# A change to a kernel

A Trainium2 kernel in raw Bass. Each change is traced through the code before it is run; then its result is given, and at the end why.

## The inputs

From the reference program:

~~~python
kernel_name = 'mk_perceiver_d2_seqx_r4_e1a62c'
~~~

The reference program's inputs, by name, type and shape:

~~~text
x: float32 [32, 32, 512]
ctx_512: float32 [32, 257, 128]
L0_xattn_Wq: float32 [2048, 512]
L0_xattn_w_kc_q: float32 [16, 128, 384]
L0_xattn_w_kc_kv: float32 [16, 128, 128]
L0_xattn_W_qr: float32 [16, 384, 64]
L0_xattn_W_kr: float32 [16, 128, 64]
L0_xattn_Wo: float32 [512, 2048]
L0_attn_Wq: float32 [512, 512]
L0_attn_bq: float32 [512]
L0_attn_Wk: float32 [512, 64]
L0_attn_bk: float32 [64]
L0_attn_Wv: float32 [512, 64]
L0_attn_bv: float32 [64]
L0_attn_Wo: float32 [512, 512]
L0_attn_bo: float32 [512]
L0_ffn_SU_ug: float32 [512]
L0_ffn_SU_dp: float32 [2048]
L0_ffn_Wscale_ug: float32 [4096]
L0_ffn_Wscale_dp: float32 [512]
L0_ffn_W_up: float32 [2048, 512]
L0_ffn_W_gate: float32 [2048, 512]
L0_ffn_W_down: float32 [512, 2048]
L1_xattn_Wq: float32 [2048, 512]
L1_xattn_w_kc_q: float32 [16, 128, 384]
L1_xattn_w_kc_kv: float32 [16, 128, 128]
L1_xattn_W_qr: float32 [16, 384, 64]
L1_xattn_W_kr: float32 [16, 128, 64]
L1_xattn_Wo: float32 [512, 2048]
L1_attn_w_qkv: float32 [512, 1536]
L1_attn_w_out: float32 [512, 512]
L1_attn_q_gamma: float32 [32]
L1_attn_k_gamma: float32 [32]
L1_ffn_gate_weight: float32 [32, 512]
L1_ffn_gate_up_proj: float32 [32, 384, 512]
L1_ffn_down_proj: float32 [32, 512, 192]
L1_ffn_layer_alpha: float32 []
~~~

## The kernel

This version passes the check below. Parts that the changes do not touch are left out, as marked.

~~~python
from contextlib import ExitStack
import numpy as np
import concourse.bass as bass
from concourse import mybir
ALU = mybir.AluOpType
ACT = mybir.ActivationFunctionType
F32 = mybir.dt.float32
F32R = mybir.dt.float32r
U32 = mybir.dt.uint32
AX_X = mybir.AxisListType.X
P = 128
BANK = 512
B, S, D = 32, 32, 512
TOK = B * S
NT = TOK // P
BPT = P // S
KD = D // P
L, DC = 257, 128
LC = (L - 1) // P
XH, XK, DCQ, RR = 16, 128, 384, 64
QC = DCQ // P
AH, DH = 16, 32
# ... lines 23 to 26 left out
FC = INTER // P
NE, EI, TOPK, TAU = 32, 192, 8, 0.05
E2 = EI - P
NEG = -1e30
L0_PACK = {"wq": D, "kcq": QC * XK, "qr": QC * RR, "kr": DC}
L1_PACK = {"wq": KD * XK, "kcq": DCQ, "qr": DCQ + DCQ // 2, "kr": DC}
OUT_PACK = DC + D
OUT_HEADS = 4
SLOT = 2560
NSLOT = 3
def columns(pack):
    at, out = 0, {}
# ... lines 39 to 42 left out
class Engine:
    def __init__(self, sem):
        self.sem, self.count, self.steps = sem, 0, []
    def __call__(self, step, *after):
        self.count += 1
        self.steps.append((step, after, True))
        return (self.sem, self.count)
    def quiet(self, step, *after):
        self.steps.append((step, after, False))
    def now(self):
        return (self.sem, self.count)
    def emit(self, eng):
        reached = {}
        def wait(mark):
# ... lines 57 to 62 left out
            sem, value = mark
            if reached.get(id(sem), 0) < value:
                eng.wait_ge(sem, value)
                reached[id(sem)] = value
        for step, after, counted in self.steps:
# ... lines 68 to 70 left out
            if counted:
                ins.then_inc(self.sem, 1)
class Slot:
    def __init__(self, ap, sem=None):
        self.ap, self.sem, self.landed = ap, sem, 0
        self.marks, self.taken = [], False
    @property
    def free(self):
        return self.marks
    @free.setter
    def free(self, marks):
        self.marks, self.taken = marks, False
class Ring:
    def __init__(self, slots):
        self.slots, self.n = slots, 0
    def take(self):
        slot = self.slots[self.n % len(self.slots)]
        self.n += 1
        assert not slot.taken, "taken again before its readers are known"
        slot.taken = True
        return slot
def build_kernel(nc, d, out, last_phase=6):
    with ExitStack() as ctx:
        def sem(name):
            return ctx.enter_context(nc.semaphore(name))
        def keep(name, shape, dt=F32):
# ... lines 97 to 105 stand in the diff
            for q in compute:
                q.quiet(None, marks)
            return marks
        banks = ctx.enter_context(nc.psum_tensor("banks", [P, 8, BANK], F32))
        def psum(first, n=1):
            return banks[:, first:first + n, :].rearrange("p a n -> p (a n)")
        x = keep("x", [P, NT, D])
        xn = Ring([Slot(keep(f"xn{i}", [P, D])) for i in range(3)])
        stats = keep("stats", [P, NT, 6])
        moments = keep("moments", [P, NT, 2])
        rstd = keep("rstd", [P, NT])
        wring = Ring([Slot(keep(f"w{i}", [P, SLOT]), sem(f"s_w{i}")) for i in range(NSLOT)])
        ident = keep("ident", [P, P])
# ... lines 119 to 122 left out
        combine_rows = nc.dram_tensor("combine_rows", (NE, TOK), F32, kind="Internal").ap()
        const = Slot(None, sem("s_const"))
        xin = [Slot(None, sem(f"s_x{i}")) for i in range(NT)]
# ... lines 126 to 132 left out
        def load_weights(src, n):
            slot = wring.take()
            ready = dma(slot, slot.ap[:, 0:n], src[:, 0:n], list(slot.free))
            return slot, ready
# ... lines 137 to 144 left out
        def normalise_tile(i):
            buf = xn.take()
            return buf, dve(lambda e: e.tensor_scalar(buf.ap[:], x[:, i, :], moments[:, i, 0:1], rstd[:, i:i + 1],
                                                      ALU.subtract, ALU.mult), rstd_ready[i], list(buf.free))
        def turn_tile(i, normalised, sink):
            buf, ready = normalised
            bank = ln_banks.take()
            for k in range(KD):
                step = lambda e, k=k: e.transpose(bank.ap[:, k * P:(k + 1) * P], buf.ap[:, k * P:(k + 1) * P], ident[:])
# ... lines 154 to 161 left out
        def layernorm(sink):
            ready, ahead = [], [normalise_tile(0)]
            for i in range(NT):
                if i + 1 < NT:
                    ahead.append(normalise_tile(i + 1))
                ready.append(turn_tile(i, ahead[i], sink))
            return ready
        def split(dst, src, after, hi_engine=None, lo_engine=None):
            hi_engine, lo_engine = hi_engine or act, lo_engine or dve
            copy = (lambda e: e.copy(dst[0], src)) if hi_engine is act else (lambda e: e.tensor_copy(dst[0], src))
            hi = hi_engine(copy, after)
            lo = lo_engine(lambda e: e.tensor_tensor(dst[1], src, dst[0], ALU.subtract), hi, after)
            return [hi, lo]
        def split_sink(dst):
            return lambda i, src, after: split(tuple(v[:, :, i * P:(i + 1) * P] for v in dst), src, after)
        def parts(w, m):
            return [(w[0], m[0]), (w[0], m[1]), (w[1], m[0])]
        def cut(pair, *index):
            return tuple(v[index] for v in pair)
        def mm_group(out_ap, pairs, after=()):
# ... lines 182 to 187 left out
        def cross_attention(name, rope_q):
# ... lines 189 to 191 left out
            with ExitStack() as arena:
                def sb(n, shape, dt=F32):
                    return arena.enter_context(nc.sbuf_tensor(f"{name}_{n}", shape, dt))
                qT = sb("qT", [P, NT, XH, P])
                q_done = [[None, None] for _ in range(XH)]
                with ExitStack() as part:
# ... lines 198 to 211 left out
                    def fetch(h):
                        weights[h] = load_weights(d[f"{name}_heads"][h], width)
# ... lines 214 to 216 left out
                    if not rope_q:
# ... lines 218 to 245 left out
                        def project(h):
                            src, ready = MQ[h]
                            for t in range(TOK // BANK):
# ... lines 249 to 253 left out
                                copy = (lambda e, t=t, bank=bank: e.copy(q_cols(h, t), tiles(bank.ap))) if t else \
# ... lines 255 to 258 left out
                        for h in range(XH + 3):
                            if h < XH:
                                fetch(h)
                                fold_1(h)
                            if 0 <= h - 1 < XH:
                                fold_2(h - 1)
                            if 0 <= h - 2 < XH:
                                fold_3(h - 2)
                                weights[h - 2][0].free = [pe.now()]
                            if 0 <= h - 3 < XH:
                                project(h - 3)
                    else:
# ... lines 271 to 278 stand in the diff
                                       for i in range(2)])
                        WS = {}
                        def split_weights(h):
                            dst = wsplit.take()
                            WS[h] = (dst, split(cut(dst.ap, slice(None)), weights[h][0].ap[:, 0:KD * XK + DCQ],
                                                [weights[h][1], list(dst.free)], act, pool))
                        ybuf = Ring([Slot(sbp(f"y_{i}", [P, 2, BANK])) for i in range(4)])
                        U, QH, Y = {}, {}, {}
                        def fold_u(h):
                            dst = ubuf.take()
                            marks = []
                            for v in range(2):
                                bank = small.take()
                                for c in range(QC):
                                    at = c * P + v * (DCQ // 2)
# ... lines 294 to 308 left out
                        def widen(h, t, c):
                            bank, dst = wide.take(), ybuf.take()
                            src, ready = QH[h, t]
                            at = KD * XK + c * P
# ... lines 313 to 317 left out
                            marks = []
# ... lines 319 to 383 left out
                craw = Ring([Slot(sb(f"craw{i}", [P, 3, DC]), sem(f"s_{name}_c{i}")) for i in range(2)])
# ... lines 385 to 396 left out
                KV, KT, PR, PT = {}, {}, {}, {}
# ... lines 398 to 473 left out
                def values(b):
                    src, ready = PT[b]
                    v, _ = KV[b]
                    kt, _ = KT[b]
# ... lines 478 to 485 left out
                def output(i, part):
                    for h in range(4 * part, 4 * part + 4):
                        step = lambda e, h=h: e.matmul(o_bank.ap, qT[:, i, h, :], wn[:, h, :], start=h == 0, stop=h == XH - 1)
                        waits = (list(o_bank.free) if h == 0 else None, ctx_done[i * BPT + BPT - 1], wn_done)
                        if h < XH - 1:
                            pe.quiet(step, *waits)
                        else:
                            m = pe(step, *waits)
# ... lines 494 to 513 left out
        def self_attention(name, groups, normed):
            nonlocal ln_banks
            start = barrier()
            tpg = AT // groups
            kw = groups * P
            vw = groups * P if normed else groups * DH
            with ExitStack() as arena:
                def sb(n, shape, dt=F32):
# ... lines 522 to 536 stand in the diff
                else:
# ... lines 538 to 544 stand in the diff
                wv, wv_ready = load_weights(d[f"{name}_wv"], KD * vw)
                w_q, w_k, w_v = (tuple(sb(f"{key}_{v}", [P, KD, n], F32R) for v in ("hi", "lo"))
                                 for key, n in (("wq", D), ("wk", kw), ("wv", vw)))
# ... lines 548 to 554 stand in the diff
                banks_o = ln_banks = Ring([Slot(psum(7))])
                hT = Ring([Slot(tuple(sb(f"hT_{v}{i}", [P, KD, P], F32R) for v in ("hi", "lo"))) for i in range(3)])
                H = {}
                NORM = {}
                def turn_input(i):
                    dst = hT.take()
                    def sink(i, src, after):
                        b_major = tuple(v[:, :, :].rearrange("p k (b s) -> p k b s", s=S) for v in dst.ap)
                        return split(b_major, src.rearrange("p k (s b) -> p k b s", s=S), [after, list(dst.free)])
# ... lines 564 to 569 left out
                qn = Ring([Slot(sb(f"qn{i}", [P, D])) for i in range(3)])
# ... lines 571 to 573 left out
                pr = Ring([Slot(sb(f"pr{i}", [P, AH, S])) for i in range(2)])
                pTb = Ring([Slot(sb(f"pTb{i}", [P, AT, P])) for i in range(2)])
                oTb = Ring([Slot(sb(f"oTb{i}", [P, AT, P])) for i in range(2)])
                if normed:
                    sq, part_c, part_s = ([sb(f"{key}{w}", [P, *shape]) for w in range(2)]
                                          for key, shape in (("sq", (D,)), ("part_c", (AH, DH)), ("part_s", (AH, DH))))
                tiny = sb("tiny", [P, NT, 8, AH])
# ... lines 581 to 591 stand in the diff
                        m[w] = act(lambda e, w=w, src=src: e.activation(sq[w][:], src, ACT.Square), ready, sq_free[w])
                    for w in range(2):
                        m[w] = dve(lambda e, w=w: e.tensor_reduce(ss[w], heads(sq[w][:]), AX_X, ALU.add), m[w])
                        sq_free[w] = m[w]
# ... lines 596 to 601 stand in the diff
                            heads(dst.ap[:]), heads(src), rs[w].rearrange("p (h o) -> p h o", o=1).to_broadcast([P, AH, DH]),
                            ALU.mult), m[w], list(dst.free))
                    for w, (src, dst, _) in enumerate(todo):
                        cosd[w] = dve(lambda e, w=w, dst=dst: e.tensor_tensor(
                            part_c[w][:], heads(dst.ap[:]), across(cosg[:, w, :]), ALU.mult), read[w], table_done, part_free[w])
                        for lo, hi in ((0, hd), (hd, 0)):
                            sind[w] = pool(lambda e, w=w, dst=dst, lo=lo, hi=hi: e.tensor_tensor(
                                part_s[w][:, :, lo:lo + hd], heads(dst.ap[:])[:, :, hi:hi + hd],
                                across(sing[:, w, lo:lo + hd]), ALU.mult), read[w], table_done, part_free[w])
                    for w, (src, dst, _) in enumerate(todo):
                        out_[w] = dve(lambda e, w=w, dst=dst: e.tensor_tensor(heads(dst.ap[:]), part_c[w][:], part_s[w][:], ALU.add),
                                      cosd[w], sind[w])
                        part_free[w] = out_[w]
                    return read, out_
                sq_free, part_free = [None, None], [None, None]
                def project(i):
                    src, h_ready = H[i]
                    got = []
                    for which, (w_, n, ring, ready) in enumerate(
                            ((w_q, D, qn, w_ready[0]), (w_k, kw, kn, w_ready[1]), (w_v, vw, vn, w_ready[2]))):
                        bank, dst = banks_qkv.take(), ring.take()
                        m = mm_group(bank.ap[:, 0:n], [p for k in range(KD) for p in parts(
                            cut(src.ap, slice(None), k, slice(None)), cut(w_, slice(None), k, slice(None)))],
                                     (list(bank.free), ready, h_ready))
                        if not normed:
                            bv = bias[("bq", "bk", "bv")[which]]
                            done = dve(lambda e, bank=bank, dst=dst, n=n, bv=bv: e.tensor_tensor(
                                dst.ap[:], bank.ap[:, 0:n], bv[:], ALU.add), m, list(dst.free), table_done)
                        if not normed:
                            bank.free = [done]
                            (Q, K, V)[which][i] = (dst, done)
# ... lines 633 to 646 stand in the diff
                    for t in range(AT):
                        step = lambda e, t=t: e.transpose(bank.ap[:, t * P:(t + 1) * P], qsrc.ap[:, t * P:(t + 1) * P], ident[:])
                        m = pe(step, ready, list(bank.free))
                    qsrc.free = [m]
                    done = act(lambda e: e.copy(dst.ap[:].rearrange("p t n -> p (t n)"), bank.ap), m, list(dst.free))
                    bank.free = [done]
                    QT[i] = (dst, done)
                    ksrc, ready = K[i]
                    kbank, kdst = banks_t.take(), kbd.take()
                    for t in range(groups):
                        step = lambda e, t=t: e.transpose(kbank.ap[:, t * P:(t + 1) * P], ksrc.ap[:, t * P:(t + 1) * P], ident[:])
                        m = pe(step, ready, list(kbank.free))
                    ksrc.free = [m]
                    marks = []
                    for j in range(HPT):
                        rows = slice(j * DH, (j + 1) * DH)
                        o = kdst.ap[rows, :, :, j * S:(j + 1) * S]
                        s_ = kbank.ap[rows, 0:groups * P].rearrange("p (t b s) -> p t b s", t=groups, s=S)
# ... lines 665 to 672 left out
                    marks = []
                    for b in range(BPT):
                        for j in range(HPT):
                            o = vdst.ap[j * S:(j + 1) * S, b, :, j * DH:(j + 1) * DH]
                            s_ = vsrc.ap[b * S:(b + 1) * S, :].rearrange("p (t j d) -> p t j d", t=groups, d=DH)
                            s_ = s_[:, :, j if normed else 0, :]
# ... lines 679 to 705 left out
                def weigh(i):
                    dst, c4 = EX[i]
                    sm, rc = tiny[:, i, 5, :], tiny[:, i, 6, :]
                    bc = lambda ap: ap.rearrange("p (h o) -> p h o", o=1).to_broadcast([P, AH, S])
                    c5 = dve(lambda e: e.tensor_reduce(sm, dst.ap[:], AX_X, ALU.add), c4)
                    c6 = dve(lambda e: e.reciprocal(rc, sm), c5)
                    c7 = pool(lambda e: e.tensor_tensor(dst.ap[:], dst.ap[:], bc(rc), ALU.mult), c6)
                    PB[i] = (dst, c7)
# ... lines 714 to 724 left out
                def mix(i):
# ... lines 726 to 728 left out
                    for t in range(AT):
                        for b in range(BPT):
                            at = t * P + b * S
# ... lines 732 to 751 left out
                def run(stage, i):
                    if 0 <= i < NT:
                        stage(i)
# ... lines 755 to 759 left out
                for i in range(NT + 5):
                    run(project, i)
                    run(attend, i - 3)
                    run(mix, i - 5)
                    run(spread, i - 2)
                    run(turn_weights, i - 4)
                    run(turn_input, i + 1)
# ... lines 767 to 772 stand in the diff
            barrier()
            with ExitStack() as arena:
                def sb(n, shape, dt=F32):
                    return arena.enter_context(nc.sbuf_tensor(f"{name}_{n}", shape, dt))
                down = sb("down", [P, FC, D])
                z = sb("z", [P, FC, TOK])
                other = z[:, FC // 2:FC, :].rearrange("p a n -> p (a n)").rearrange("p (a n) -> p a n", a=FC)
# ... lines 780 to 782 left out
                ws_up = sb("ws_up", [P, FC])
                ws_gate = sb("ws_gate", [P, FC])
                ws_down = sb("ws_down", [P, D])
                su = sb("su", [P, FC])
                ugs = Ring([Slot(tuple(sb(f"ug_{v}{i}", [P, KD * P], F32R) for v in ("hi", "lo"))) for i in range(3)])
                sg = Ring([Slot(sb(f"sg{i}", [P, TOK])) for i in range(2)])
# ... lines 789 to 796 stand in the diff
                def scale_sink(i, src, after):
                    scale = su_ug[:].rearrange("p (k o) -> p k o", o=1).to_broadcast([P, KD, P])
                    return [dve(lambda e: e.tensor_tensor(hs[:, :, i * P:(i + 1) * P], src, scale, ALU.mult), after, tabs_ready)]
                got = []
                banks_d = Ring([Slot(psum(4)), Slot(psum(5))])
                for q in range(FC // 4):
                    slot, ready = load_weights(d["wdT"][q], 4 * D)
                    for a in range(4):
                        bank = banks_d.take()
                        m = mm_group(bank.ap, [(had[:, 1, :], slot.ap[:, a * D:(a + 1) * D])], (list(bank.free), ready, tabs_ready))
                        got.append(act(lambda e, n=4 * q + a, bank=bank: e.copy(down[:, n, :], bank.ap), m))
                        bank.free = [got[-1]]
                    slot.free = [m]
                ln_banks = Ring([Slot(psum(6)), Slot(psum(7))])
                h_ready = layernorm(scale_sink)
# ... lines 812 to 817 left out
                tmp = z[:, 0:2, :].rearrange("p a n -> p (a n)").rearrange("p (k n) -> p k n", k=KD)
                tmp2 = z[:, 2:4, :].rearrange("p a n -> p (a n)").rearrange("p (k n) -> p k n", k=KD)
                hx_ready = []
                banks_h = Ring([Slot(psum(i)) for i in range(4)])
                free = None
                for t in range(TOK // BANK):
                    cols_ = slice(t * BANK, (t + 1) * BANK)
                    got = []
                    for k in range(KD):
                        bank = banks_h.take()
                        m = mm_group(bank.ap, [(had[:, 0, :], hs[:, k, cols_])], (list(bank.free), h_ready, tabs_ready))
                        got.append(act(lambda e, k=k, bank=bank: e.copy(tmp[:, k, :], bank.ap), m, free))
# ... lines 830 to 836 stand in the diff
                for n, s_ in enumerate(pairs.slots):
                    s_.free = [[banks_h, banks_h, banks_d, ln_banks][n].slots[j + (2 if n == 1 else 0)].free for j in range(2)]
                    s_.free = [m for f in s_.free for m in f]
                stages = [(down[:], other, 1), (other, down[:], 2), (down[:], other, 4), (other, down[:], 8)]
                stage_marks = [got]
                def butterfly_steps():
                    for src, dst, stride in stages:
                        marks = []
                        before = stage_marks[-1]
                        for n, o in enumerate(butterfly_ops(src, dst, stride)):
                            marks.append((dve if n % 2 else pool)(lambda e, o=o: e.tensor_tensor(*o), before))
# ... lines 848 to 851 left out
                def split_up(n):
# ... lines 853 to 855 left out
                    slot, landed = uw["slot"]
                    at = ((a % 2) * 2 + u) * KD * P
                    w_ = ugs.take()
# ... lines 859 to 863 left out
                for a in range(FC):
                    gate, up = pairs.take(), pairs.take()
                    for u, unit in ((1, gate), (0, up)):
# ... lines 867 to 869 left out
                        w_, ready = uw[n]
# ... lines 871 to 883 left out
                    z1 = dve(lambda e, a=a, sgb=sgb, up=up: e.scalar_tensor_tensor(
# ... lines 885 to 894 left out
                for i in range(NT):
# ... lines 896 to 898 left out
                    buf = xn.take()
# ... lines 900 to 902 left out
                    buf.free = [f2]
                    x_written(i, f2)
        def experts(name):
            nonlocal ln_banks
            barrier()
            with ExitStack() as arena:
                def sb(n, shape, dt=F32):
                    return arena.enter_context(nc.sbuf_tensor(f"{name}_{n}", shape, dt))
                gate = sb("gate", [P, KD, NE])
                alpha = sb("alpha", [P, 1])
# ... lines 913 to 925 stand in the diff
                at = sb("at", [P, NT, TOPK], U32)
                atf = sb("atf", [P, NT, TOPK])
                rw = sb("rw", [P, NT, TOPK])
                act_ = sb("act_", [P, NT, TOPK])
                fb = sb("fb", [P, NT, TOPK])
# ... lines 931 to 941 stand in the diff
                                                                      tuple(v[:, k, :] for v in gates))],
                                 (h_ready, gate_ready))
                lg = bank.ap[:, 0:NT * NE].rearrange("p (i n) -> p i n", i=NT)
                chain(lambda e: e.tensor_reduce(one[:, 0, :], lg, AX_X, ALU.max), m)
                c1 = chain(lambda e: e.tensor_tensor(pb[:], lg, per_tile(one[:, 0, :], NE), ALU.subtract))
                c2 = act(lambda e: e.activation(pb[:], pb[:], ACT.Exp), c1)
                chain(lambda e: e.tensor_reduce(one[:, 1, :], pb[:], AX_X, ALU.add), c2)
                chain(lambda e: e.reciprocal(one[:, 2, :], one[:, 1, :]))
                chain(lambda e: e.tensor_tensor(pb[:], pb[:], per_tile(one[:, 2, :], NE), ALU.mult))
                for i in range(NT):
# ... lines 952 to 974 left out
                chain(lambda e: e.tensor_tensor(rw[:], rw[:], per_tile(one[:, 7, :], TOPK), ALU.mult))
                pick = sb("pick", [P, NT, NE])
                over_tiles = iota[:].rearrange("p (o n) -> p o n", o=1).to_broadcast([P, NT, NE])
                over_experts = lambda ap: ap.to_broadcast([P, NT, NE])
                for k in range(TOPK):
                    dst = pick if k else combine
                    chain(lambda e, k=k, dst=dst: e.tensor_tensor(dst[:], over_tiles, over_experts(atf[:, :, k:k + 1]), ALU.is_equal))
                    chain(lambda e, k=k, dst=dst: e.tensor_tensor(dst[:], dst[:], over_experts(rw[:, :, k:k + 1]), ALU.mult))
# ... lines 983 to 1028 stand in the diff
                            m = mm_group(unit.ap[:, t * BANK:(t + 1) * BANK],
                                         [p for k in range(KD) for p in parts(
                                             cut(w_.ap, slice(None), slice(k * 2 * EI + col, k * 2 * EI + col + P)),
# ... lines 1032 to 1068 stand in the diff
                            cut(z_.ap, slice(None), tok), cut(down.ap, slice(None), slice(n * D, (n + 1) * D)))]
                        m = mm_group(bank.ap, products, (list(bank.free), z1a[1], z1c[1], z2_ready, ready))
                        done = dve(lambda e, i=i, bank=bank: e.tensor_tensor(x[:, i, :], x[:, i, :], bank.ap, ALU.add),
# ... lines 1072 to 1091 stand in the diff
        phases = [lambda: cross_attention("L0x", False), lambda: self_attention("L0a", KVH, False),
                  lambda: hadamard_ffn("L0f"), lambda: cross_attention("L1x", True),
                  lambda: self_attention("L1a", AT, True), lambda: experts("L1f")]
        for phase in phases[:last_phase]:
            prior = [q.now() for q in compute]
            phase()
        stored = Slot(None, sem("s_stored"))
        for i in range(NT):
            end = dma(stored, out[i * P:(i + 1) * P, :], x[:, i, :], x_ready[i])
        sp.quiet(None, end)
        with nc.Block() as block:
            @block.sync
            def _(eng):
                sp.emit(eng)
            @block.tensor
            def _(eng):
                pe.emit(eng)
            @block.scalar
            def _(eng):
                act.emit(eng)
            @block.vector
            def _(eng):
                dve.emit(eng)
            @block.gpsimd
            def _(eng):
                pool.emit(eng)
def constants():
# ... lines 1119 to 1132 left out
    sp = sq[:, (j + DCQ // 2) % DCQ] * np.where(j < DCQ // 2, f(1), f(-1))
# ... lines 1134 to 1138 left out
    c["acos"] = np.tile(np.cos(fa).astype(f), (BPT, 1))
    c["asin"] = np.tile((np.sin(fa) * sa).astype(f), (BPT, 1))
    c["mask"] = np.tile(np.where(np.arange(S)[:, None] >= np.arange(S)[None, :], f(0), f(NEG)), (BPT, 1)).astype(f)
# ... lines 1142 to 1152 left out
    def padded(a, rows=P):
# ... lines 1154 to 1164 left out
        both = np.concatenate([i[g + "w_kc_kv"], wo_t], 2).reshape(XH // OUT_HEADS, OUT_HEADS, P, OUT_PACK)
# ... lines 1166 to 1196 left out
    for n, key in enumerate(("wq", "wk", "wv")):
        o[f"L1a_{key}"] = by_partition(qkv[:, n * D:(n + 1) * D])
    o["L1a_wo"] = by_partition(i[a + "w_out"])
    for key, g in (("gq", "q_gamma"), ("gk", "k_gamma")):
# ... lines 1201 to 1206 left out
    gu = i[a + "gate_up_proj"].transpose(0, 2, 1)
    dn = i[a + "down_proj"].transpose(0, 2, 1)
    experts = np.zeros((NE, P, SLOT), f)
# ... lines 1210 to 1215 left out
        at = KD * 2 * EI
# ... lines 1217 to 1236 left out
~~~

## The check

Each version is built for the chip and then run in the instruction-level simulator with its race detector on. The run must end, and the outputs must be finite and agree with the reference within bounds. A version can fail by a data race, a semaphore race, a deadlock, NaN or inf, wrong values, a read of memory that it has not written, or a refusal by the build. The simulator fills memory that was never written with NaN and refuses most reads of bytes that still belong to an earlier tile.

## Change 1, to the kernel above

~~~diff
--- before.py
+++ after.py
@@ -97,9 +97,9 @@
             return ctx.enter_context(nc.sbuf_tensor(name, shape, dt))
         pe, act, dve, pool, sp = (Engine(sem(f"s_{n}")) for n in ("pe", "act", "dve", "pool", "sp"))
         compute = (pe, act, dve, pool)
-        def dma(slot, dst, src, *after):
+        def dma(slot, dst, src, *after, queue=None):
             slot.landed += 16
-            sp.quiet(lambda e: e.dma_start(dst, src).then_inc(slot.sem, 16), *after)
+            (queue or sp).quiet(lambda e: e.dma_start(dst, src).then_inc(slot.sem, 16), *after)
             return (slot.sem, slot.landed)
         def barrier():
             marks = [q.now() for q in compute]
@@ -271,8 +271,8 @@
                         cosq = sbp("cosq", [P, QC, S])
                         sinq = sbp("sinq", [P, QC, S])
                         tabs = Slot(None, sem(f"s_{name}_tabs"))
-                        dma(tabs, cosq[:].rearrange("p a n -> p (a n)"), d["cosq"], prior)
-                        tabs_ready = dma(tabs, sinq[:].rearrange("p a n -> p (a n)"), d["sinq"], prior)
+                        dma(tabs, cosq[:].rearrange("p a n -> p (a n)"), d["cosq"], queue=act)
+                        tabs_ready = dma(tabs, sinq[:].rearrange("p a n -> p (a n)"), d["sinq"], queue=act)
                         ubuf = Ring([Slot(sbp(f"u_{i}", [P, 2, QC, DC])) for i in range(2)])
                         qh = Ring([Slot(tuple(sbp(f"qh_{v}{i}", [P, BANK], F32R) for v in ("hi", "lo"))) for i in range(2)])
                         wsplit = Ring([Slot(tuple(sbp(f"ws_{v}{i}", [P, KD * XK + DCQ], F32R) for v in ("hi", "lo")))
@@ -522,15 +522,15 @@
                     return arena.enter_context(nc.sbuf_tensor(f"{name}_{n}", shape, dt))
                 mask = sb("mask", [P, S])
                 tabs = Slot(None, sem(f"s_{name}_tabs"))
-                dma(tabs, mask[:], d["mask"], prior)
+                dma(tabs, mask[:], d["mask"], queue=act)
                 if normed:
                     cosg, sing = sb("cosg", [P, 2, DH]), sb("sing", [P, 2, DH])
                     gam = sb("gam", [P, 4, DH])
                     for n, g in enumerate(("gq", "gq_roll", "gk", "gk_roll")):
-                        dma(tabs, gam[:, n, :], d[g].to_broadcast([P, DH]), prior)
+                        dma(tabs, gam[:, n, :], d[g].to_broadcast([P, DH]), queue=act)
                     for n in range(2):
-                        dma(tabs, cosg[:, n, :], d["acos"], prior)
-                        tabs_ready = dma(tabs, sing[:, n, :], d["asin"], prior)
+                        dma(tabs, cosg[:, n, :], d["acos"], queue=act)
+                        tabs_ready = dma(tabs, sing[:, n, :], d["asin"], queue=act)
                     g1 = dve(lambda e: e.tensor_tensor(cosg[:], cosg[:], gam[:, 0::2, :], ALU.mult), tabs_ready)
                     g2 = dve(lambda e: e.tensor_tensor(sing[:], sing[:], gam[:, 1::2, :], ALU.mult), tabs_ready)
                     table_done = [g1, g2]
@@ -538,7 +538,7 @@
                     bias = {}
                     for key, n in (("bq", D), ("bk", kw), ("bv", vw), ("bo", D)):
                         bias[key] = sb(key, [P, n])
-                        tabs_ready = dma(tabs, bias[key][:], d[f"{name}_{key}"].to_broadcast([P, n]), prior)
+                        tabs_ready = dma(tabs, bias[key][:], d[f"{name}_{key}"].to_broadcast([P, n]), queue=act)
                     table_done = [tabs_ready]
                 wq, wq_ready = load_weights(d[f"{name}_wq"], KD * D)
                 wk, wk_ready = load_weights(d[f"{name}_wk"], KD * kw)
@@ -548,7 +548,7 @@
                 w_ready = []
                 for dst, slot, ready, n in ((w_q, wq, wq_ready, D), (w_k, wk, wk_ready, kw), (w_v, wv, wv_ready, vw)):
                     w_ready.append(split(cut(dst, slice(None)), slot.ap[:, 0:KD * n].rearrange("p (k n) -> p k n", k=KD),
-                                         [ready], act, pool))
+                                         [ready], act, pool if slot is wk else dve))
                     slot.free = w_ready[-1]
                 wo, wo_ready = load_weights(d[f"{name}_wo"], KD * D)
                 w_o = wo.ap[:, 0:KD * D].rearrange("p (k n) -> p k n", k=KD)
@@ -581,11 +581,9 @@
                 banks_qkv = Ring([Slot(psum(i)) for i in range(3)])
                 banks_t = Ring([Slot(psum(3)), Slot(psum(4))])
                 banks_a = Ring([Slot(psum(5)), Slot(psum(6))])
-                Q, K, V, QT, KB, VB, PB, OB, EX, PTB = ({} for _ in range(10))
-                def normalise(i, todo):
-                    heads = lambda ap: ap.rearrange("p (h d) -> p h d", d=DH)
-                    across = lambda ap: ap.rearrange("p (o d) -> p o d", o=1).to_broadcast([P, AH, ap.shape[-1]])
-                    hd = DH // 2
+                Q, K, V, QT, KB, VB, PB, OB, EX, PTB, PJ = ({} for _ in range(11))
+                heads = lambda ap: ap.rearrange("p (h d) -> p h d", d=DH)
+                def head_norms(i, todo):
                     ss, rs = ([tiny[:, i, 2 * w + n, :] for w in range(2)] for n in range(2))
                     m = {}
                     for w, (src, dst, ready) in enumerate(todo):
@@ -596,6 +594,11 @@
                     for w in range(2):
                         m[w] = dve(lambda e, w=w: e.tensor_scalar(ss[w], ss[w], 1.0 / DH, 1e-6, ALU.mult, ALU.add), m[w])
                         m[w] = pool(lambda e, w=w: e.tensor_tensor(rs[w], ss[w], power[:], ALU.pow), m[w])
+                    return m
+                def normalise(i, todo, m):
+                    across = lambda ap: ap.rearrange("p (o d) -> p o d", o=1).to_broadcast([P, AH, ap.shape[-1]])
+                    hd = DH // 2
+                    rs = [tiny[:, i, 2 * w + 1, :] for w in range(2)]
                     read, cosd, sind, out_ = {}, {}, {}, {}
                     for w, (src, dst, _) in enumerate(todo):
                         read[w] = dve(lambda e, w=w, src=src, dst=dst: e.tensor_tensor(
@@ -633,14 +636,19 @@
                         got.append((bank, dst, m))
                     src.free = [m]
                     if normed:
-                        read, done = normalise(i, [(bank.ap, dst, m) for bank, dst, m in got[:2]])
-                        for w in range(2):
-                            got[w][0].free = [read[w]]
-                            (Q, K)[w][i] = (got[w][1], done[w])
+                        todo = [(bank.ap, dst, m) for bank, dst, m in got[:2]]
+                        PJ[i] = (got, todo, head_norms(i, todo))
                         bank, dst, m = got[2]
                         done = act(lambda e: e.copy(dst.ap[:], bank.ap), m, list(dst.free))
                         bank.free = [done]
                         V[i] = (dst, done)
+                def finish_projection(i):
+                    if normed:
+                        got, todo, norms = PJ[i]
+                        read, done = normalise(i, todo, norms)
+                        for w in range(2):
+                            got[w][0].free = [read[w]]
+                            (Q, K)[w][i] = (got[w][1], done[w])
                 def spread(i):
                     qsrc, ready = Q[i]
                     bank, dst = banks_t.take(), qTb.take()
@@ -767,6 +775,7 @@
                     run(normalise_input, i + 2)
                     run(weigh, i - 3)
                     run(output, i - 5)
+                    run(finish_projection, i)
                 wo.free = [pe.now()]
         def hadamard_ffn(name):
             nonlocal ln_banks
@@ -789,8 +798,8 @@
                 tabs = Slot(None, sem(f"s_{name}_tabs"))
                 for dst, key in ((su_ug[:], "su_ug"), (had[:].rearrange("p a n -> p (a n)"), "had"), (su_dp[:], "su_dp"),
                                  (ws_up[:], "ws_up"), (ws_gate[:], "ws_gate")):
-                    dma(tabs, dst, d[key], prior)
-                tabs_ready = dma(tabs, ws_down[:], d["ws_down"].to_broadcast([P, D]), prior)
+                    dma(tabs, dst, d[key], queue=act)
+                tabs_ready = dma(tabs, ws_down[:], d["ws_down"].to_broadcast([P, D]), queue=act)
                 scaled = dve(lambda e: e.tensor_tensor(su[:], ws_up[:], su_dp[:], ALU.mult), tabs_ready)
                 hT = tuple(sb(f"hT_{v}", [P, KD, TOK], F32R) for v in ("hi", "lo"))
                 hs = z[:, 4:8, :]
@@ -830,7 +839,7 @@
                         bank.free = [got[-1]]
                     one = butterfly(dve, tmp, tmp2, 1, [got, free])
                     two = butterfly(dve, tmp2, tmp, 2, one)
-                    done = split(tuple(v[:, :, cols_] for v in hT), tmp, two, act, pool)
+                    done = split(tuple(v[:, :, cols_] for v in hT), tmp, two)
                     free = done
                     hx_ready += done
                 pairs = Ring([Slot(psum(2 * i, 2)) for i in range(4)])
@@ -913,13 +922,11 @@
                 iota = sb("iota", [P, NE])
                 order = sb("order", [P, TOPK])
                 tabs = Slot(None, sem(f"s_{name}_tabs"))
-                dma(tabs, gate[:].rearrange("p k n -> p (k n)"), d["gate"], prior)
-                dma(tabs, iota[:], d["iota"], prior)
-                dma(tabs, order[:], d["order"], prior)
-                tabs_ready = dma(tabs, alpha[:], d["alpha"].to_broadcast([P, 1]), prior)
-                ln_banks = Ring([Slot(psum(6)), Slot(psum(7))])
+                dma(tabs, gate[:].rearrange("p k n -> p (k n)"), d["gate"], queue=act)
+                dma(tabs, iota[:], d["iota"], queue=act)
+                dma(tabs, order[:], d["order"], queue=act)
+                tabs_ready = dma(tabs, alpha[:], d["alpha"].to_broadcast([P, 1]), queue=act)
                 hT = tuple(sb(f"hT_{v}", [P, KD, TOK], F32R) for v in ("hi", "lo"))
-                h_ready = layernorm(split_sink(hT))
                 combine = sb("combine", [P, NT, NE])
                 pb = sb("pb", [P, NT, NE])
                 top = sb("top", [P, NT, TOPK])
@@ -931,11 +938,44 @@
                 one = sb("one", [P, 10, NT])
                 def chain(step, *after):
                     return dve(step, dve.now(), *after)
+                def lone(step, *after):
+                    return pool(step, pool.now(), *after)
                 def per_tile(ap, n):
                     return ap.rearrange("p (i o) -> p i o", o=1).to_broadcast([P, NT, n])
                 gates = tuple(sb(f"gate_{v}", [P, KD, NE], F32R) for v in ("hi", "lo"))
                 gate_ready = split(cut(gates, slice(None)), gate[:], [tabs_ready])
-                bank = Slot(psum(0))
+                ln_banks = Ring([Slot(psum(0)), Slot(psum(1))])
+                bank = Slot(psum(6))
+                wgu = Ring([Slot(tuple(sb(f"wgu_{v}{i}", [P, KD * 2 * EI], F32R) for v in ("hi", "lo"))) for i in range(2)])
+                wdn = Ring([Slot(tuple(sb(f"wdn_{v}{i}", [P, 3 * D], F32R) for v in ("hi", "lo"))) for i in range(2)])
+                z1b = Ring([Slot(tuple(sb(f"z1_{v}{i}", [P, TOK], F32R) for v in ("hi", "lo"))) for i in range(3)])
+                z2b = Ring([Slot(tuple(sb(f"z2_{v}{i}", [P, TOK], F32R) for v in ("hi", "lo"))) for i in range(2)])
+                work = Ring([Slot(sb(f"work{i}", [P, TOK])) for i in range(3)])
+                crow = Ring([Slot(sb(f"crow{i}", [P, TOK]), sem(f"s_{name}_c{i}")) for i in range(2)])
+                W, WD, WG, C, Z1, Z2 = ({} for _ in range(6))
+                rows_stored = [None]
+                GU = KD * 2 * EI
+                def fetch(e_):
+                    W[e_] = load_weights(d["experts"][e_], SLOT if e_ % 2 == 0 else SLOT - D)
+                def fetch_row(e_):
+                    row = crow.take()
+                    C[e_] = (row, dma(row, row.ap[:], combine_rows[e_:e_ + 1, :].to_broadcast([P, TOK]),
+                                      list(row.free), rows_stored[0]))
+                def split_weights(e_):
+                    slot, ready = W[e_]
+                    dst = wgu.take()
+                    WG[e_] = (dst, split(cut(dst.ap, slice(None)), slot.ap[:, 0:GU], [ready, list(dst.free)], act, lone))
+                    if e_ % 2 == 0:
+                        WD[e_ // 2] = (wdn.take(), [])
+                    down, marks = WD[e_ // 2]
+                    at, n = (0, 2 * D) if e_ % 2 == 0 else (2 * D, D)
+                    marks += split(cut(down.ap, slice(None), slice(at, at + n)), slot.ap[:, GU:GU + n],
+                                   [ready, list(down.free)], act, lone)
+                    slot.free = WG[e_][1] + marks[-2:]
+                fetch(0)
+                fetch(1)
+                split_weights(0)
+                h_ready = layernorm(split_sink(hT))
                 for i in range(NT):
                     m = mm_group(bank.ap[:, i * NE:(i + 1) * NE],
                                  [p for k in range(KD) for p in parts(cut(hT, slice(None), k, slice(i * P, (i + 1) * P)),
@@ -983,46 +1023,10 @@
                     if k:
                         chain(lambda e: e.tensor_tensor(combine[:], combine[:], pick[:], ALU.add))
                 routed = dve.now()
-                cT = sb("cT", [NE, TOK])
-                unit = Slot(psum(2, 2))
-                for i in range(NT):
-                    m = pe(lambda e, i=i: e.transpose(unit.ap[0:NE, i * P:(i + 1) * P], combine[:, i, :], ident[:]), routed)
-                c3 = act(lambda e: e.copy(cT[:], unit.ap[0:NE, :]), m)
-                rows = Slot(None, sem(f"s_{name}_rows"))
-                rows_stored = dma(rows, combine_rows, cT[:], c3)
-                wgu = Ring([Slot(tuple(sb(f"wgu_{v}{i}", [P, KD * 2 * EI], F32R) for v in ("hi", "lo"))) for i in range(2)])
-                wdn = Ring([Slot(tuple(sb(f"wdn_{v}{i}", [P, 3 * D], F32R) for v in ("hi", "lo"))) for i in range(2)])
-                z1b = Ring([Slot(tuple(sb(f"z1_{v}{i}", [P, TOK], F32R) for v in ("hi", "lo"))) for i in range(3)])
-                z2b = Ring([Slot(tuple(sb(f"z2_{v}{i}", [P, TOK], F32R) for v in ("hi", "lo"))) for i in range(2)])
-                work = Ring([Slot(sb(f"work{i}", [P, TOK])) for i in range(3)])
-                crow = Ring([Slot(sb(f"crow{i}", [P, TOK]), sem(f"s_{name}_c{i}")) for i in range(2)])
                 units = Ring([Slot(psum(0, 2)), Slot(psum(2, 2)), Slot(psum(4, 2))])
-                units.slots[0].free = [c1]
-                units.slots[1].free = [c3]
-                outs = Ring([Slot(psum(6)), Slot(psum(7))])
-                for s_, o in zip(outs.slots, ln_banks.slots):
-                    s_.free = list(o.free)
-                W, WD, WG, C, Z1, Z2 = ({} for _ in range(6))
-                GU = KD * 2 * EI
-                def fetch(e_):
-                    W[e_] = load_weights(d["experts"][e_], SLOT if e_ % 2 == 0 else SLOT - D)
-                    row = crow.take()
-                    C[e_] = (row, dma(row, row.ap[:], combine_rows[e_:e_ + 1, :].to_broadcast([P, TOK]),
-                                      list(row.free), rows_stored))
-                def split_weights(e_):
-                    slot, ready = W[e_]
-                    dst = wgu.take()
-                    WG[e_] = (dst, split(cut(dst.ap, slice(None)), slot.ap[:, 0:GU], [ready, list(dst.free)], act, pool))
-                    if e_ % 2 == 0:
-                        WD[e_ // 2] = (wdn.take(), [])
-                    down, marks = WD[e_ // 2]
-                    at, n = (0, 2 * D) if e_ % 2 == 0 else (2 * D, D)
-                    marks += split(cut(down.ap, slice(None), slice(at, at + n)), slot.ap[:, GU:GU + n],
-                                   [ready, list(down.free)], act, pool)
-                    slot.free = WG[e_][1] + marks[-2:]
+                units.slots[0].free = ln_banks.slots[0].free + ln_banks.slots[1].free
                 def hidden(e_):
                     w_, ready = WG[e_]
-                    row, row_ready = C[e_]
                     def product(col):
                         unit = units.take()
                         for t in range(2):
@@ -1032,37 +1036,57 @@
                                              cut(hT, slice(None), k, slice(t * BANK, (t + 1) * BANK)))],
                                          (list(unit.free), ready, h_ready))
                         return unit, m
-                    def gated(gate_ap, g_done, up_ap, u_done, rows, dst, dst_free):
+                    def begin(gate_ap, g_done, rows):
                         buf = work.take()
+                        return buf, act(lambda e: e.activation(buf.ap[rows, :], gate_ap, ACT.Silu), g_done, list(buf.free))
+                    def weigh(buf, a1, rows):
+                        row, row_ready = C[e_]
+                        return lone(lambda e: e.tensor_tensor(buf.ap[rows, :], buf.ap[rows, :], row.ap[rows, :], ALU.mult),
+                                    a1, row_ready)
+                    def finish(buf, a2, up_ap, u_done, rows, dst, dst_free):
                         b_ = buf.ap[rows, :]
-                        a1 = act(lambda e: e.activation(b_, gate_ap, ACT.Silu), g_done, list(buf.free))
-                        a2 = pool(lambda e: e.tensor_tensor(b_, b_, row.ap[rows, :], ALU.mult), a1, row_ready)
                         a3 = dve(lambda e: e.tensor_tensor(b_, up_ap, b_, ALU.mult), a2, u_done)
-                        done = split(tuple(v[rows, :] for v in dst.ap), b_, [a3, dst_free])
-                        buf.free = done
-                        return a1, a3, done
+                        buf.free = split(tuple(v[rows, :] for v in dst.ap), b_, [a3, dst_free], lo_engine=lone)
+                        return a3
                     everything = slice(0, P)
+                    mine, other = (slice(0, E2), slice(E2, P)) if e_ % 2 == 0 else (slice(E2, P), slice(0, E2))
                     g, g_done = product(0)
                     u, u_done = product(2 * P)
-                    z1 = z1b.take()
-                    a1, a3, done = gated(g.ap, g_done, u.ap, u_done, everything, z1, list(z1.free))
-                    g.free, u.free = [a1], [a3]
-                    Z1[e_] = (z1, done)
-                    gu, done = product(P)
-                    if e_ % 2 == 0:
-                        z2 = z2b.take()
-                        Z2[e_ // 2] = (z2, [])
-                    z2, marks = Z2[e_ // 2]
-                    mine, other = (slice(0, E2), slice(E2, P)) if e_ % 2 == 0 else (slice(E2, P), slice(0, E2))
-                    a1, a3, done = gated(gu.ap[other, :], done, gu.ap[mine, :], done, mine, z2, list(z2.free))
-                    gu.free = [a1, a3]
-                    marks += done
-                    row.free = [a3]
-                    w_.free = [pe.now()]
-                def contribute(pair):
+                    buf1, a1 = begin(g.ap, g_done, everything)
+                    g.free = [a1]
+                    gu, gu_done = product(P)
+                    buf2, b1 = begin(gu.ap[other, :], gu_done, mine)
+                    w_.free = [gu_done]
+                    def finish_first():
+                        a2 = weigh(buf1, a1, everything)
+                        z1 = z1b.take()
+                        u.free = [finish(buf1, a2, u.ap, u_done, everything, z1, list(z1.free))]
+                        Z1[e_] = (z1, buf1.free)
+                    def finish_rest():
+                        if e_ % 2 == 0:
+                            Z2[e_ // 2] = (z2b.take(), [])
+                        z2, marks = Z2[e_ // 2]
+                        a2 = weigh(buf2, b1, mine)
+                        b3 = finish(buf2, a2, gu.ap[mine, :], gu_done, mine, z2, list(z2.free))
+                        gu.free = [b1, b3]
+                        marks += buf2.free
+                        C[e_][0].free = [b3]
+                    return finish_first, finish_rest
+                first = hidden(0)
+                cT = sb("cT", [NE, TOK])
+                unit = Slot(psum(6, 2))
+                for i in range(NT):
+                    m = pe(lambda e, i=i: e.transpose(unit.ap[0:NE, i * P:(i + 1) * P], combine[:, i, :], ident[:]), routed)
+                c3 = act(lambda e: e.copy(cT[:], unit.ap[0:NE, :]), m)
+                rows = Slot(None, sem(f"s_{name}_rows"))
+                rows_stored[0] = dma(rows, combine_rows, cT[:], c3)
+                outs = Ring([Slot(psum(6)), Slot(psum(7))])
+                for s_ in outs.slots:
+                    s_.free = [c3]
+                def contribute(pair, tiles):
                     z1a, z1c, (z2, z2_ready) = Z1[2 * pair], Z1[2 * pair + 1], Z2[pair]
                     down, ready = WD[pair]
-                    for i in range(NT):
+                    for i in tiles:
                         bank = outs.take()
                         tok = slice(i * P, (i + 1) * P)
                         products = [p for n, z_ in enumerate((z1a[0], z2, z1c[0])) for p in parts(
@@ -1072,20 +1096,28 @@
                                    m, x_ready[i])
                         bank.free = [done]
                         x_ready[i] = [done]
-                    for s_ in (z1a[0], z1c[0], z2, down):
-                        s_.free = [m]
-                fetch(0)
-                fetch(1)
-                split_weights(0)
+                    if NT - 1 in tiles:
+                        for s_ in (z1a[0], z1c[0], z2, down):
+                            s_.free = [m]
+                fetch_row(0)
+                fetch_row(1)
+                AHEAD = 3
                 for e_ in range(NE + 2):
                     if e_ + 1 < NE:
                         split_weights(e_ + 1)
                     if e_ < NE:
-                        hidden(e_)
+                        finish_first, finish_rest = hidden(e_) if e_ else first
+                        finish_first()
                     if e_ + 2 < NE:
                         fetch(e_ + 2)
                     if e_ >= 2 and e_ % 2 == 0:
-                        contribute(e_ // 2 - 1)
+                        contribute(e_ // 2 - 1, range(AHEAD))
+                    if e_ < NE:
+                        finish_rest()
+                    if e_ + 2 < NE:
+                        fetch_row(e_ + 2)
+                    if e_ >= 2 and e_ % 2 == 0:
+                        contribute(e_ // 2 - 1, range(AHEAD, NT))
         ln_banks = None
         for i in range(NT):
             x_written(i, x_ready[i])
~~~

### Trace

1. Hunks, in order.
- `dma` gains `queue=`; the wait list and `dma_start` go to that engine.
- L1x, self-attention, FFN and experts table loads (`cosq`, `sinq`, `mask`, `gam`, `cosg`, `sing`, `bias`, `su_ug`, `had`, `su_dp`, `ws_up`, `ws_gate`, `ws_down`, `gate`, `iota`, `order`, `alpha`): issued from `act`, `prior` dropped.
- `w_q`, `w_v` low halves and the FFN `hT` low half move from `pool` to `dve`.
- `normalise` is cut into `head_norms` and `normalise`; `finish_projection(i)` ends each trip; banks 0 to 2, rings `qn`, `kn`.
- Experts: `ln_banks` 6,7 becomes 0,1; logits bank 0 becomes 6; `lone` added; `fetch(0)`, `fetch(1)`, `split_weights(0)` move before the layernorm; `fetch_row` is separate; `hidden` is cut in three; `hidden(0)` precedes the `cT` transposes, now in banks 6,7; `contribute` is cut at tile 3.

2. Do the table DMAs overwrite the last phase's SBUF without `prior`? `barrier()` queues `q.quiet(None, marks)` on every compute engine, `act` included, so the `dma_start` follows a wait on all four counts. `self_attention` and `experts` print their `barrier()` before the loads, and so does the FFN. The head of `cross_attention` (lines 189 to 191) is left out, so the `cosq` case is not decided. The Trainium skill, "DMA: Bandwidth & Descriptors", lists ACT as an HWDGE issuer of plain copies. No cast occurs. Each `tabs_ready` carries the full count, 112 in L1a: 1 + 4 + 2 loads would be 7, and the loop issues 2 per trip, so 1 + 4 + 4 = 9 loads and 144. The last mark equals the total.

3. Low halves on `dve`: `lo` waits on `hi` and `after`, and `dve` already writes F32R in `split_sink`. In the FFN `free = done` still holds both marks, and the `tmp` copies wait on it.

4. Projection rings. `project(0)` takes banks 0, 1, 2; bank 2 is freed in `project`, banks 0 and 1 by `finish_projection(0)` at the end of trip 0, before `project(1)` takes them. The `taken` assertion holds for i = 0 to 7. `Q[i]` is set in trip i and read by `spread` in trip i + 2. `normalise` waits on `m[w]`, the pool `pow`, which follows the `dve` reduce and the `act` Square, so the PSUM readers of one bank are chained. `rs` is again `tiny[:, i, 2w+1, :]`. `sq_free[w]` and `part_free[w]` are still set before their next use.

5. Expert banks 0,1 and 6. The barrier covers the first use of both. `units.slots[0].free` collects both layernorm banks' marks. Slots 1 and 2 (banks 2 to 5) start empty and have no earlier user in this phase. The `cT` transposes write banks 6,7 after `routed`, a `dve` count later than `c1`, the last printed read of `lg`; lines 952 to 974 are left out, but any `dve` read there also precedes `routed`. `outs` waits on `c3`. Transposes write partitions 0:32, columns up to 1024, two banks.

6. `units` by hand. e=0: `g` slot 0, `u` slot 1, `g.free=[a1]`, `gu` slot 2. `finish_first` frees slot 1, `finish_rest` frees slot 2 with `[b1, b3]`. e=1 takes 0, 1, 2 again, all freed by the end of trip 0; the same holds at e=16 and e=31. In `gu`, `b1` on `act` reads one half and `b3` on `dve` the other, and `b3` follows `b1` through `a2`.

7. `work`, three slots, two takes per expert. e=0 takes 0, 1; e=1 takes 2, 0; e=2 takes 1, 2. Both are freed in the expert's own trip. `buf.free` is `[hi, lo]`, and `hi` follows `a3`, so the next Silu waits for every reader. `Z1[e_] = (z1, buf1.free)` keeps the list just assigned; a later assignment replaces the attribute and leaves that list alone.

8. `z1b`, `z2b`, `wdn`, `wgu`. `z1b`: trips 0, 1, 2 take slots 0, 1, 2; trip 2's second `contribute` (tiles 3 to 7, containing `NT - 1`) frees 0 and 1; trips 3 and 4 take them; trip 4 frees 2 and 0; trip 5 takes 2. `z2b`: trip 0 slot 0, trip 2 slot 1, trip 4 slot 0, freed at the end of trip 2. `wdn`: `split_weights(2)` in trip 1 takes slot 1, `split_weights(4)` in trip 3 takes slot 0, freed in trip 2. `wgu` is freed in `hidden`; `hidden(0)` ran before the loop, so `split_weights(2)` finds slot 0 free. The free mark is the last group's `m`; the Trainium skill, "TensorE: Matmul & The Clock Gate", states that matmuls complete in program order. Trips 32 and 33: `contribute(15)` runs in trip 32, nothing in 33.

9. `crow` and `wring`. `fetch_row(0)` and `(1)` come after `rows_stored[0]` is set. `C[e_][0].free = [b3]`: `b3` waits on the second `weigh`, and `lone` puts `pool.now()` before it, so the first `weigh` has finished too. `fetch_row(e_ + 2)` follows `finish_rest`. `wring`: `fetch(e_ + 2)` takes the slot of expert e_ − 1, freed by `split_weights(e_ − 1)` two trips earlier. `lone` is not `act`, and serves only as `lo_engine`, a plain callable.

10. Can waits form a cycle? Every mark is returned by a step already recorded, so each wait points backwards in trace order, and each queue is emitted in that order. `hidden(0)` puts two Silu on `act` after the Exp `c2` and before `c3`; they need only PE groups recorded before the transposes. `pool.now()` can be 0 only if pool has no counted step, and `reached.get(...) < value` skips that.

11. New pool operands. `weigh` and `lo` read `buf`, `row` and `dst[0]`, all SBUF; `up_ap` and `gate_ap` in PSUM stay on `dve` and `act`. For `mine` = 64:128 all three operands start at partition 64. Pool reading and writing F32R already occurs in `split_weights`; the partition-offset form is new. `buf2` rows read by `weigh` are the rows `begin` wrote.

12. Space. The same tensors are allocated in the experts arena, and all stay live until it closes, so the total is unchanged.

13. Early `split_weights(0)`. Its `act` copy and pool subtract write `wgu`, `wdn` after the barrier on both engines, and wait on `ready`. The `fetch` DMAs stay on `sp` and wait on `slot.free`, which `wo.free = [pe.now()]` and the `w_ready` marks supply.

14. Weighing. No printed line gives a fault certain on any schedule. The riskiest new access is the ACT-issued table write without `prior`, closed by `q.quiet(None, marks)` in `barrier()` where that call is printed; the L1x case rests on omitted lines. Next comes the reuse of bank 6, closed by `routed` and `s_.free = [c3]`. The forecast is a pass, with a data race on the tables as the likeliest alternative.

Verdict before the run: it passes the check (chance of passing: 77 in 100).

### Result

The version passed the check.

## Why change 1 passed

A near version failed with a data race:

~~~text
RaceCondition: Serialization hazard (Pool instruction with Q7 core 4 reading SBUF partitions 64-79 then Pool instruction with Q7 core 0 reading SBUF partitions 64-79): the earlier instruction is Pool instruction #563 and engine Pool is only synchronized with Pool instructions through #560 when the current instruction issues; two Q7 cores both reading, or both writing, the same 16 SBUF partitions at the same time can corrupt data and hang the Pool engine (seen on trn2 hardware). Make the Pool engine wait for the earlier instruction's completion before it issues the current one.
Earlier instruction:
[cut]
~~~

From that version to this one:

~~~diff
--- before.py
+++ after.py
@@ -939,4 +939,6 @@
                 def chain(step, *after):
                     return dve(step, dve.now(), *after)
+                def lone(step, *after):
+                    return pool(step, pool.now(), *after)
                 def per_tile(ap, n):
                     return ap.rearrange("p (i o) -> p i o", o=1).to_broadcast([P, NT, n])
@@ -963,5 +965,5 @@
                     slot, ready = W[e_]
                     dst = wgu.take()
-                    WG[e_] = (dst, split(cut(dst.ap, slice(None)), slot.ap[:, 0:GU], [ready, list(dst.free)], act, pool))
+                    WG[e_] = (dst, split(cut(dst.ap, slice(None)), slot.ap[:, 0:GU], [ready, list(dst.free)], act, lone))
                     if e_ % 2 == 0:
                         WD[e_ // 2] = (wdn.take(), [])
@@ -969,5 +971,5 @@
                     at, n = (0, 2 * D) if e_ % 2 == 0 else (2 * D, D)
                     marks += split(cut(down.ap, slice(None), slice(at, at + n)), slot.ap[:, GU:GU + n],
-                                   [ready, list(down.free)], act, pool)
+                                   [ready, list(down.free)], act, lone)
                     slot.free = WG[e_][1] + marks[-2:]
                 fetch(0)
@@ -1040,10 +1042,10 @@
                     def weigh(buf, a1, rows):
                         row, row_ready = C[e_]
-                        return pool(lambda e: e.tensor_tensor(buf.ap[rows, :], buf.ap[rows, :], row.ap[rows, :], ALU.mult),
+                        return lone(lambda e: e.tensor_tensor(buf.ap[rows, :], buf.ap[rows, :], row.ap[rows, :], ALU.mult),
                                     a1, row_ready)
                     def finish(buf, a2, up_ap, u_done, rows, dst, dst_free):
                         b_ = buf.ap[rows, :]
                         a3 = dve(lambda e: e.tensor_tensor(b_, up_ap, b_, ALU.mult), a2, u_done)
-                        buf.free = split(tuple(v[rows, :] for v in dst.ap), b_, [a3, dst_free])
+                        buf.free = split(tuple(v[rows, :] for v in dst.ap), b_, [a3, dst_free], lo_engine=lone)
                         return a3
                     everything = slice(0, P)
~~~

The exposed place is the Pool queue in `experts`. `finish_rest` issues `weigh(buf2, b1, mine)` on half the partitions: with `E2 = EI - P` = 64, `mine` is 64:128 for odd experts. Q7 cores are counted from the operand's start partition, so there core 0 reads partitions 64-79, while a full-height Pool instruction reads them with core 4. The rule comes from the message: two cores reading, or writing, the same 16 partitions at once is a hazard, even with no data shared. The Trainium skill, "GPSIMD Engine Reference", states that consecutive Pool instructions are no barrier between cores.

In the near version `weigh` called `pool` with only `a1, row_ready`. The message does not name the pair. It is likely an odd expert's half-height `weigh` issued behind a full-height `weigh` or a `split_weights` subtract, with Pool synchronized only through #560 and no wait covering #563.

`return pool(step, pool.now(), *after)` closes it: each `lone` instruction waits for the completion count of every earlier Pool instruction, and `weigh` and the `split_weights` subtracts now go through it. The same diff moves the `lo` subtract of `finish` from `dve` to Pool, also through `lone`. In the kernel before the change, the half-height `a2` likely was protected because its Silu `a1` stood on `act` behind the `hi` copy that waited on `a3`, and so on the full-height `a2`. The chip was not run.

The trace in hindsight. The trace passed the version without naming the Q7 hazard. Step 11 called the partition-offset form "new" and tested memory and start partitions, not Q7 cores. Step 9 quoted the closing wait, `pool.now()` in `lone`, but only for `crow`. Step 14 ranked the table DMAs riskiest.

Step 2 miscounts: "112 in L1a" should be 144, as it then corrects (9 loads). Step 9 is false in "freed by `split_weights(e_ − 1)` two trips earlier" for e_ = 1, where `split_weights(0)` runs before the loop, and for e_ = 0, where the slot is left from the previous phase. Step 9 is also false in saying that `lone` "serves only as `lo_engine`": `weigh` calls it directly, and that call closes the hazard. Step 8's "Trips 32 and 33" holds.

Steps 2 and 5 rested on left-out lines. The simulator pass shows no race on `cosq`, `sinq` or bank 6.

To carry over. When a change reorders Pool compute instructions or gives them operands with different start partitions, check each pair on the Pool queue, not only neighbours, for different Q7 cores both reading, or both writing, the same 16 partitions, and find the wait or explicit drain that covers the earlier instruction's completion.
